# A change to a kernel

A Trainium2 kernel in raw Bass. Each change is traced through the code before it is run; then its result is given, and at the end why.

## The inputs

The reference program's inputs, by name, type and shape:

~~~text
x: float32 [32, 256, 256]
cond_2048: float32 [32, 512]
itok_S_0_1023: int32 [256]
mask_BxS_ff1: float32 [32, 256]
mask_BxS_ik0: int32 [32, 256]
L0_cond_W_ada: float32 [512, 768]
L0_cond_b_ada: float32 [768]
L0_cond_gamma: float32 [256]
L0_cond_beta: float32 [256]
L0_cond_W_in: float32 [256, 1024]
L0_cond_conv_w: float32 [512, 1, 4]
L0_cond_conv_b: float32 [512]
L0_cond_W_xp: float32 [512, 96]
L0_cond_W_dt: float32 [64, 512]
L0_cond_b_dt: float32 [512]
L0_cond_A_log: float32 [512, 16]
L0_cond_D_param: float32 [512]
L0_cond_W_out: float32 [512, 256]
L1_cond_norm_w: float32 [256]
L1_cond_norm_b: float32 [256]
L1_cond_q_w: float32 [256, 256]
L1_cond_q_b: float32 [256]
L1_cond_k_w: float32 [256, 256]
L1_cond_k_b: float32 [256]
L1_cond_v_w: float32 [256, 256]
L1_cond_v_b: float32 [256]
L1_cond_emb_w: float32 [512, 512]
L1_cond_emb_b: float32 [512]
L1_cond_sb_norm_w: float32 [256]
L1_cond_sb_norm_b: float32 [256]
L1_cond_out_w: float32 [256, 256]
L1_cond_out_b: float32 [256]
L2_cond_ln_g: float32 [256]
L2_cond_ln_b: float32 [256]
L2_cond_ada_w: float32 [768, 512]
L2_cond_ada_b: float32 [768]
L2_cond_in_proj_w: float32 [1024, 256]
L2_cond_conv_w: float32 [512, 4]
L2_cond_conv_b: float32 [512]
L2_cond_x_proj_w: float32 [96, 512]
L2_cond_dt_proj_w: float32 [512, 64]
L2_cond_dt_proj_b: float32 [512]
L2_cond_A_log: float32 [512, 16]
L2_cond_D_param: float32 [512]
L2_cond_out_proj_w: float32 [256, 512]
L3_cond_norm_scale: float32 [256]
L3_cond_norm_bias: float32 [256]
L3_cond_Wq: float32 [256, 256]
L3_cond_bq: float32 [256]
L3_cond_Wk: float32 [256, 256]
L3_cond_bk: float32 [256]
L3_cond_Wv: float32 [256, 256]
L3_cond_bv: float32 [256]
L3_cond_film_emb_W: float32 [512, 512]
L3_cond_film_emb_b: float32 [512]
L3_cond_film_norm_scale: float32 [256]
L3_cond_film_norm_bias: float32 [256]
L3_cond_film_out_W: float32 [256, 256]
L3_cond_film_out_b: float32 [256]
~~~

## The kernel

This version passes the check below. Parts that the changes do not touch are left out, as marked.

~~~python
from contextlib import ExitStack
import numpy as np
import concourse.bass as bass
from concourse import mybir
F32 = mybir.dt.float32
F32R = mybir.dt.float32r
I32 = mybir.dt.int32
ALU = mybir.AluOpType
ACT = mybir.ActivationFunctionType
X = mybir.AxisListType.X
P = 128
B, S, D = 32, 256, 256
GB = 2
NG = B // GB
T = GB * S
R = T // P
RB = S // P
DC = D // P
DI = 512
IC = DI // P
NS = 16
TAPS = 4
DTR = 64
H, DH = 16, 16
EPS = 1e-5
STEPS = 2 * NS
RING = 4
AHEAD = 2
PER = NS // 2
C_RING = 3
C_USES = [len(range(k, STEPS, C_RING)) for k in range(C_RING)]
PAIRS = H // 2
HP = PAIRS // 2
EXP_CAP = 1e18
COLS = {}
def _col(name, n):
    COLS[name] = (sum(w for _, w in COLS.values()), n)
# ... lines 38 to 44 left out
NCOL = sum(w for _, w in COLS.values())
ROWS = ["a_v_b", "a_out_b", "l_q_b", "l_v_b", "l_out_b"]
SITES = ["m0", "a", "m1", "l"]
MODW = 2560
SCALE_AT = {"m0": 256, "a": 768, "m1": 1280 + 256, "l": 2048}
SHIFT_AT = {"m0": 0, "a": 1024, "m1": 1280, "l": 2304}
GATE_AT = {"m0": 512, "m1": 1280 + 512}
class Piece:
    def __init__(self, sem, name, events, banks=()):
        self.name = name
        self.events = {e: list(v) for e, v in events.items() if v}
        self.sem = {e: sem(f"{name}_{e}") for e in self.events}
        self.where = {n: (e, k + 1) for e, v in self.events.items() for k, n in enumerate(v)}
        self.bank = dict(banks)
        self.made = {e: 0 for e in self.events}
    def of(self, name):
        return self.sem[self.where[name][0]]
    def upto(self, g, name):
        e, k = self.where[name]
        return g * len(self.events[e]) + k
    def next(self, name):
        e, _ = self.where[name]
        assert self.events[e][self.made[e] % len(self.events[e])] == name, (self.name, e, name)
        self.made[e] += 1
        return self.sem[e]
def front_piece(sem, name):
# ... lines 71 to 73 left out
        act.append(f"tap{m}")
        if m:
            act.append(f"u{m - 1}")
    act += [f"u{IC - 1}"] + [f"z{m}" for m in range(IC)] + ["xd", "bchi"]
    act += ["e0", "e1", "l0", "l1", "e2", "e3", "l2", "l3"]
    dve = ["st", "cur", "mv", "xh"] + [f"cv{m}_{s}" for m in range(IC) for s in (1, 2, 3)] + ["bclo"]
    dve += ["mn0", "mn1", "dt0", "dt1", "mn2", "mn3", "dt2", "dt3"]
    pool = ["var", "rstd"] + [f"dtx{m}" for m in range(IC)]
    uses = [("h0", 0), ("h1", 1)]
# ... lines 83 to 85 left out
def back_piece(sem, name, gather):
    if gather:
        ev = {"pe": ["y0", "y1", "g0", "g1"], "act": ["yo0", "yo1"]}
        uses = [("y0", 0), ("y1", 1), ("g0", 2), ("g1", 0)]
    else:
        ev = {"pe": ["g0", "g1"]}
        uses = [("g0", 0), ("g1", 1)]
    return Piece(sem, name, ev | {"dve": ["mul0", "mul1", "x0", "x1"]}, uses)
# ... lines 94 to 99 left out
        ps = range(z * HP, (z + 1) * HP)
# ... lines 101 to 121 left out
def linattn_piece(sem):
    pe = ["h0", "h1", "q", "k", "v", "qt", "kt", "at", "y", "h20", "h21", "out"]
    act = ["hc0", "hc1", "qe", "v_", "ke0", "ke1", "qtc", "ktc", "hc20", "hc21"]
    dve = ["st", "cur", "kcur", "mv", "kmask", "masked", "nmask", "xh", "qm", "qs", "kb0", "kb1", "km", "qsum", "qrec", "qn", "krec", "kn0", "kn1",
           "atm", "st2", "mv2", "xh2", "xo"]
    pool = ["var", "rstd", "var2", "rstd2"]
    uses = [("h", 0), ("q", 1), ("k", 2), ("v", 0), ("qt", 1),
            ("kt", 2), ("at", 0), ("y", 1), ("h2", 2), ("out", 0)]
    return Piece(sem, "linattn", {"pe": pe, "act": act, "dve": dve, "pool": pool}, uses)
def scan_piece(sem, name):
    pe, dve = ["zb0"], []
    for s in range(STEPS + 3):
        if s + 1 < STEPS:
            pe.append(f"zb{s + 1}")
        if 2 <= s < STEPS + 2:
            if (s - 2) % PER == 0:
                pe.append(f"du{(s - 2) // PER}")
            pe.append(f"red{s - 2}")
        if s < STEPS:
            dve.append(f"dbx{s}")
        if s >= PER + 2 and (s - 2) % PER == 0:
            dve.append(f"yg{(s - 2) // PER - 1}")
        if s < STEPS:
            dve.append(f"scan{s}")
    act = [f"exp{q}" for q in range(STEPS)]
    pool = [f"{what}{q}" for q in range(STEPS) for what in ("mul", "add")]
    return Piece(sem, name, {"pe": pe, "act": act, "dve": dve, "pool": pool})
FRONT_PH, REST_PH, BACK_PH, ATTN_PH, LIN_PH = 11, 2, 2, 28, 9
WEIGHT = {
# ... lines 151 to 159 left out
              1.6],
          "lin_a": [1, 1, 1, 1, 1, 1, 1, 1, 1],
          "lin_b": [1, 1, 1, 1, 1, 1, 1, 1, 1]}
AT = {"spread": 0.1, "reduce": 0.3, "restart": 0.5, "decay": 0.1, "scan": 0.33, "times_c": 0.05, "load": 0.2}
LAG = {"pe": 0.389, "act": 0.7, "dve": 0.9, "pool": 0.9, "sp": 0.9}
R_FREE = ["v_", "qlo", "klo", "rc0", "x31", "ye1", "x30", "rc4"]
SIDE = [("rest0", 0, 0), ("attn_b", -1, 0), ("back1", -2, 0), ("lin_a", -2, 0), ("front1", -1, 0),
        ("rest1", -1, 1), ("lin_b", -2, 1), ("keep", -1, 1), ("back0", 0, 1), ("attn_a", 0, 1), ("front0", 1, 1)]
SCAN = [("scan0", 0), ("scan1", -1)]
FIRST_IT, LAST_IT, LOOP_FROM, LOOP_TO = -1, NG + 1, 3, NG - 1
def alive(i, off):
    return not isinstance(i, int) or 0 <= i + off < NG
def before_side(i, at):
    while True:
        at -= 1
        if at < 0:
            at, i = len(SIDE) - 1, i - 1
        if isinstance(i, int) and i < FIRST_IT:
            return None
        if alive(i, SIDE[at][1]):
            return SIDE[at][0], i + SIDE[at][1]
def before_scan(i, at):
    while True:
        at -= 1
        if at < 0:
            at, i = 1, i - 1
        if isinstance(i, int) and i < FIRST_IT:
            return None
        if alive(i, SCAN[at][1]):
            return SCAN[at][0], i + SCAN[at][1]
def build(nc, a, out):
    ctx = ExitStack()
    with ctx:
        def sb(name, shape, dt=F32):
            return ctx.enter_context(nc.sbuf_tensor(name, shape, dt))
        def sem(name):
            return ctx.enter_context(nc.semaphore(name))
# ... lines 197 to 204 left out
        pick = sb("pick", [P, 2 * NS], F32R)
# ... lines 206 to 218 left out
        dt_ = sb("dt", [P, IC, T])
        dtx = [sb(f"dtx{l}", [P, IC, T]) for l in range(2)]
        sz = [sb(f"sz{l}", [P, IC, T]) for l in range(2)]
        bcr = [sb(f"bcr{l}", [P, T], F32R) for l in range(2)]
        da = [sb(f"da{k}", [P, 2, GB, S]) for k in range(AHEAD + 1)]
        hw = [sb(f"hw{k}", [P, 2, T]) for k in range(RING)]
        cs = [sb(f"cs{k}", [P, 2, T]) for k in range(C_RING)]
        x_b = sb("x_b", [P, R, D])
        x_c = sb("x_c", [P, R, D])
        gate = sb("gate", [P, GB, D])
# ... lines 229 to 231 left out
        mv = sb("mv", [P, R, 2])
        rstd = sb("rstd", [P, R])
        cur = sb("cur", [P, 2, DC, GB])
        xd = sb("xd", [DTR + 2 * NS, T])
# ... lines 236 to 257 left out
        qmx = rec[:, 0, :, :]
        qrs = rec[:, 1, :, :]
        ps = ctx.enter_context(nc.psum_tensor("ps", [P, 8, T], F32))
        zb = [ps[:, 2 * k:2 * k + 2, :] for k in range(2)]
        yps = ps[:, 4, :]
        side = [ps[:, 5 + k, :] for k in range(3)]
        gates_dram = nc.dram_tensor("gates_scratch", (2, B, D), F32, kind="Internal").ap()
        c_dram = nc.dram_tensor("c_scratch", (2, NS, T), F32, kind="Internal").ap()
        loaded = sem("loaded")
        c_out = [sem("c_rows0_out"), sem("c_rows1_out")]
        c_in = [[sem(f"c_slice{l}_{k}_in") for k in range(C_RING)] for l in range(2)]
        gates_out = sem("gates_out")
        xin = sem("xin")
# ... lines 271 to 276 left out
        fr = [front_piece(sem, "front0"), front_piece(sem, "front1")]
# ... lines 278 to 282 left out
        def flat(t, n):
            return t[:].rearrange("p a b -> p (a b)")[:, 0:n]
# ... lines 285 to 300 left out
        def col(name, k=0, n=1):
            at0, _ = COLS[name]
            return cols[:, at0 + k:at0 + k + n]
        def rowb(name):
            r = ROWS.index(name)
            return ones[32 * (r % 4):32 * (r % 4) + 1, :], rows[32 * (r % 4):32 * (r % 4) + 1, r // 4, :]
# ... lines 307 to 309 left out
        busy = {}
        def number(name, g):
            return {"keep": (kp, g), "rest0": (fr[0], g), "rest1": (fr[1], g), "front0": (fr[0], g), "front1": (fr[1], g), "back0": (bk[0], g), "back1": (bk[1], g),
                    "attn_a": (at, 2 * g), "attn_b": (at, 2 * g + 1), "lin_a": (li, 2 * g),
                    "lin_b": (li, 2 * g + 1), "scan0": (sc[0], g), "scan1": (sc[1], g)}[name]
        def after(eng, prev):
            if prev is not None:
                kind, n = number(*prev)
                for e, v in kind.events.items():
                    eng.wait_ge(kind.sem[e], (n + 1) * len(v))
        def u_is_free(eng, m):
            if busy["scan"] is not None:
                kind, n = number(*busy["scan"])
                eng.wait_ge(kind.of(f"du{m}"), kind.upto(n, f"du{m}"))
        def c_rows_are_out(eng, l, g):
            other = g - 2 if l == 0 else g + 1
            if alive(0, other) if isinstance(other, int) else True:
                eng.wait_ge(c_out[1 - l], 16 * other + 16)
            elif g > 0:
                eng.wait_ge(c_out[l], 16 * g)
        def loads_of_piece(act, kind, v, g, prev):
            if prev is not None and prev[0] in ("lin_a", "lin_b"):
                store_result(act, prev[1], 0 if prev[0] == "lin_a" else 1)
            if kind == "front" and v == 0:
                act.dma_start(xhat[:, :, :], xv[:, bass.ds(g * R, R), :]).then_inc(xin, 16)
            if kind == "back":
                for b in range(GB):
                    act.dma_start(gate[:, b, :], gates_dram[v, bass.ds(g * GB + b, 1), :].broadcast_to([P, D]))\
                       .then_inc(gin[v], 16)
                if v == 0:
                    act.dma_start(x_b[:, :, :], xv[:, bass.ds(g * R, R), :]).then_inc(xb_in, 16)
            if kind == "attn":
                act.dma_start(mrow[:, :], a["amask_row"][bass.ds(2 * g + v, 1), :]).then_inc(min_, 16)
            if kind == "lin":
                act.dma_start(kmrow[:, :], a["kmask_row"][bass.ds(2 * g + v, 1), :].broadcast_to([P, S]))\
                   .then_inc(kmin, 16)
        def store_result(act, g, b):
            act.dma_start(ov[:, bass.ds((GB * g + b) * RB, RB), :], x_c[:, RB * b:RB * (b + 1), :])\
               .then_inc(stored, 16)
        def ln_stats(dve, pc, n, src, tiles, tag="", also=None):
            for r in range(tiles):
                ins = nc.vector.bn_stats(stats[:, r, :], src(r))
            ins.then_inc(pc.next("st" + tag), 1)
            if also is not None:
                also()
            dve.wait_ge(pc.of("st" + tag), pc.upto(n, "st" + tag))
            nc.vector.tensor_copy(small[:, 7:8], one_col[:, 0:1])
            for r in range(tiles):
                ins = nc.vector.bn_aggr(mv[:, r, :], stats[:, r, :])
            ins.then_inc(pc.next("mv" + tag), 1)
        def ln_rstd(pool, pc, n, tiles, tag=""):
            pool.wait_ge(pc.of("mv" + tag), pc.upto(n, "mv" + tag))
            nc.gpsimd.tensor_tensor(rstd[:, 0:tiles], mv[:, 0:tiles, 1], eps[:, 0:tiles], ALU.add).then_inc(pc.next("var" + tag), 1)
            pool.wait_ge(pc.of("var" + tag), pc.upto(n, "var" + tag))
            nc.gpsimd.tensor_tensor(rstd[:, 0:tiles], rstd[:, 0:tiles], nhalf[:, 0:tiles], ALU.pow).then_inc(pc.next("rstd" + tag), 1)
        def ln_apply(dve, pc, n, src, tiles, tag=""):
            dve.wait_ge(pc.of("rstd" + tag), pc.upto(n, "rstd" + tag))
            for r in range(tiles):
                ins = nc.vector.tensor_scalar(xhat[:, r, :], src(r), mv[:, r, 0:1], rstd[:, r:r + 1],
                                              ALU.subtract, ALU.mult)
            ins.then_inc(pc.next("xh" + tag), 1)
        def front_tensor(pe, l, g, prev):
            pc = fr[l]
            after(pe, prev)
            yield
            yield
            pe.wait_ge(pc.of("xh"), pc.upto(g, "xh"))
            for c in range(DC):
                for b in range(GB):
# ... lines 379 to 402 left out
            for c in range(IC):
                ins = nc.tensor.matmul(side[pc.bank["xp"]][0:DTR + 2 * NS, :], w_xp[l][:, c, :], u[:, c, :],
                                       start=(c == 0), stop=(c == IC - 1))
            ins.then_inc(pc.next("xp"), 1)
            yield
            pe.wait_ge(pc.of("xd"), pc.upto(g, "xd"))
            for m in range(2):
                low_rank(l, m)
            yield
            yield
        def low_rank(l, m):
            pc = fr[l]
            nc.tensor.matmul(side[pc.bank[f"d{m}"]], w_dt[l][:, m * P:(m + 1) * P], xd[0:DTR, :],
                             start=True, stop=True).then_inc(pc.next(f"d{m}"), 1)
        def rest_tensor(pe, l, g, prev):
            pc = fr[l]
            pe.wait_ge(pc.of("bclo"), pc.upto(g, "bclo"))
            low_rank(l, 2)
            pe.wait_ge(pc.of("dt0"), pc.upto(g, "dt0"))
            low_rank(l, 3)
            yield
            yield
        def front_scalar(act, l, g, prev):
# ... lines 426 to 430 left out
            for c in range(DC):
                act.wait_ge(pc.of(f"h{c}"), pc.upto(g, f"h{c}"))
                if c == 0:
                    act.wait_ge(pc.of("cur"), pc.upto(g, "cur"))
                for b in range(GB):
                    ins = nc.scalar.activation(hT[:, c, b * S:(b + 1) * S],
# ... lines 437 to 440 left out
            def silu_u(m):
                act.wait_ge(pc.of(f"cv{m}_3"), pc.upto(g, f"cv{m}_3"))
                nc.scalar.activation(u[:, m, :], u[:, m, :], ACT.Silu).then_inc(pc.next(f"u{m}"), 1)
            for m in range(IC):
# ... lines 445 to 458 left out
                    yield
            yield
            act.wait_ge(pc.of("xp"), pc.upto(g, "xp"))
            c_rows_are_out(act, l, g)
            nc.scalar.activation(xd[:, :], side[pc.bank["xp"]][0:DTR + 2 * NS, :], ACT.Copy).then_inc(pc.next("xd"), 1)
            nc.scalar.activation(bcr[l][0:32, :], side[pc.bank["xp"]][DTR:DTR + 32, :], ACT.Copy).then_inc(pc.next("bchi"), 1)
            yield
            for m in range(2):
                exp_dt(act, l, g, m)
# ... lines 468 to 471 left out
        def exp_dt(act, l, g, m):
            pc = fr[l]
            act.wait_ge(pc.of(f"d{m}"), pc.upto(g, f"d{m}"))
            nc.scalar.activation(dt_[:, m, :], side[pc.bank[f"d{m}"]], ACT.Exp,
                                 bias=col(f"m{l}_b_dt", m)).then_inc(pc.next(f"e{m}"), 1)
        def ln_dt(act, l, g, m):
            pc = fr[l]
            act.wait_ge(pc.of(f"mn{m}"), pc.upto(g, f"mn{m}"))
            nc.scalar.activation(dt_[:, m, :], dt_[:, m, :], ACT.Ln, bias=one_col[:, 0:1])\
              .then_inc(pc.next(f"l{m}"), 1)
        def rest_scalar(act, l, g, prev):
            for m in (2, 3):
                exp_dt(act, l, g, m)
            yield
            for m in (2, 3):
                ln_dt(act, l, g, m)
            yield
        def front_vector(dve, l, g, prev):
# ... lines 490 to 499 left out
            for m in range(IC):
                bank = side[pc.bank[f"m{m}"]].rearrange("p (b s) -> p b s", b=GB)
                um = u[:, m, :].rearrange("p (b s) -> p b s", b=GB)
                for s in range(1, TAPS):
                    dve.wait_ge(pc.of(f"cv{m}_{s - 1}" if s > 1 else f"tap{m}"), pc.upto(g, f"cv{m}_{s - 1}" if s > 1 else f"tap{m}"))
                    nc.vector.scalar_tensor_tensor(
                        out=um[:, :, s:], in0=bank[:, :, 0:S - s], scalar=col(f"m{l}_conv_w", m * TAPS + TAPS - 1 - s),
                        in1=um[:, :, s:], op0=ALU.mult, op1=ALU.add).then_inc(pc.next(f"cv{m}_{s}"), 1)
                if m % 2:
                    yield
            yield
            yield
            yield
            dve.wait_ge(pc.of("bchi"), pc.upto(g, "bchi"))
            nc.vector.tensor_tensor(bcr[l][32:64, :], side[pc.bank["xp"]][DTR:DTR + 32, :],
                                              bcr[l][0:32, :], ALU.subtract).then_inc(pc.next("bclo"), 1)
            yield
            for m in range(2):
                cap(dve, l, g, m)
# ... lines 519 to 522 left out
        def cap(dve, l, g, m):
            pc = fr[l]
            dve.wait_ge(pc.of(f"e{m}"), pc.upto(g, f"e{m}"))
            nc.vector.tensor_scalar(dt_[:, m, :], dt_[:, m, :], EXP_CAP, None, ALU.min)\
              .then_inc(pc.next(f"mn{m}"), 1)
        def step_size(dve, l, g, m):
            pc = fr[l]
            dve.wait_ge(pc.of(f"l{m}"), pc.upto(g, f"l{m}"))
            nc.vector.scalar_tensor_tensor(
                out=dt_[:, m, :], in0=side[pc.bank[f"d{m}"]], scalar=col(f"m{l}_b_dt", m),
                in1=dt_[:, m, :], op0=ALU.add, op1=ALU.max).then_inc(pc.next(f"dt{m}"), 1)
        def rest_vector(dve, l, g, prev):
            for m in (2, 3):
                cap(dve, l, g, m)
            yield
            for m in (2, 3):
                step_size(dve, l, g, m)
            yield
        def front_pool(pool, l, g, prev):
            pc = fr[l]
            after(pool, prev)
            yield
            ln_rstd(pool, pc, g, R)
            for _ in range(FRONT_PH - 2):
                yield
            for m in range(2):
                times_u(pool, l, g, m)
            yield
        def times_u(pool, l, g, m):
            pc = fr[l]
            pool.wait_ge(pc.of(f"dt{m}"), pc.upto(g, f"dt{m}"))
            nc.gpsimd.tensor_tensor(dtx[l][:, m, :], dt_[:, m, :], u[:, m, :], ALU.mult)\
              .then_inc(pc.next(f"dtx{m}"), 1)
        def rest_pool(pool, l, g, prev):
            yield
            for m in (2, 3):
                times_u(pool, l, g, m)
            yield
        def copy_coef(pc, site, g):
            c0 = SITES.index(site) * 2 * DC
            nc.vector.tensor_copy(cur[:, :, :, :].rearrange("p a c b -> p (a c) b"),
                                            coef[:, c0:c0 + 2 * DC, bass.ds(g * GB, GB)]).then_inc(pc.next("cur"), 1)
        def reduce(pe, l, g, q):
            pc = sc[l]
            pe.wait_ge(pc.of(f"add{q}"), pc.upto(g, f"add{q}"))
            nc.tensor.matmul(yps, ident[:, :], hw[q % RING][:, 0, :], start=False, stop=(q % PER == PER - 1))\
              .then_inc(pc.next(f"red{q}"), 1)
        def scan_tensor(pe, l, g, before, follows):
            pc = sc[l]
            if before is not None:
                kind, n = number(*before)
            def spread(q):
                if q >= 2:
                    pe.wait_ge(pc.of(f"scan{q - 2}"), pc.upto(g, f"scan{q - 2}"))
                elif before is not None:
                    pe.wait_ge(kind.of(f"scan{STEPS + q - 2}"), kind.upto(n, f"scan{STEPS + q - 2}"))
                for k in range(2):
                    row = 2 * (q % PER) + k
                    ins = nc.tensor.matmul(zb[q % 2][:, k, :], pick[:, row:row + 1].broadcast_to([P, P]), bcr[l][:, :],
                                           start=True, stop=True)
                ins.then_inc(pc.next(f"zb{q}"), 1)
            def skip_term(m):
                if m:
                    pe.wait_ge(pc.of(f"yg{m - 1}"), pc.upto(g, f"yg{m - 1}"))
                elif before is not None:
                    pe.wait_ge(kind.of("yg3"), kind.upto(n, "yg3"))
                nc.tensor.matmul(yps, diag_d[:, l, m, :], u[:, m, :], start=True, stop=False)\
                  .then_inc(pc.next(f"du{m}"), 1)
            yield 0
            pe.wait_ge(fr[l].of("bchi"), fr[l].upto(g, "bchi"))
            pe.wait_ge(fr[l].of("bclo"), fr[l].upto(g, "bclo"))
            spread(0)
            for s in range(STEPS):
                if s + 1 < STEPS:
                    yield s + AT["spread"]
                    spread(s + 1)
                if s >= 2 and (s - 2) % PER == 0:
                    yield s + AT["restart"]
                    skip_term((s - 2) // PER)
# ... lines 602 to 608 left out
        def scan_scalar(act, l, g, before, follows):
            pc = sc[l]
            def decay(q):
                c = q // PER
                if q % PER == 0:
                    act.wait_ge(fr[l].of(f"dt{c}"), fr[l].upto(g, f"dt{c}"))
                if q > AHEAD:
                    act.wait_ge(pc.of(f"scan{q - AHEAD - 1}"), pc.upto(g, f"scan{q - AHEAD - 1}"))
                elif before is not None:
                    kind, n = number(*before)
                    last = f"scan{max(x for x in range(STEPS) if x % (AHEAD + 1) == q)}"
                    act.wait_ge(kind.of(last), kind.upto(n, last))
                for k in range(2):
                    at0 = c * NS + 2 * (q % PER) + k
                    ins = nc.scalar.activation(
                        da[q % (AHEAD + 1)][:, k, :, 1:S],
                        dt_[:, c, :].rearrange("p (b s) -> p b s", b=GB)[:, :, 1:S],
                        ACT.Exp, scale=a_neg[:, l, at0:at0 + 1])
                ins.then_inc(pc.next(f"exp{q}"), 1)
            yield 0
            for q in range(AHEAD):
                decay(q)
            for s in range(STEPS - AHEAD):
                yield s + AT["decay"]
                decay(s + AHEAD)
        def gated(dve, l, g, c):
            pc = sc[l]
            last = f"red{PER * (c + 1) - 1}"
            dve.wait_ge(pc.of(last), pc.upto(g, last))
            nc.vector.tensor_tensor(dtx[l][:, c, :], yps, sz[l][:, c, :], ALU.mult)\
              .then_inc(pc.next(f"yg{c}"), 1)
        def scan_vector(dve, l, g, before, follows):
            pc = sc[l]
            yield 0
            for s in range(STEPS):
                c, tile, z = s // PER, hw[s % RING], zb[s % 2]
                yield s
                if s % PER == 0:
                    dve.wait_ge(fr[l].of(f"dtx{c}"), fr[l].upto(g, f"dtx{c}"))
                dve.wait_ge(pc.of(f"zb{s}"), pc.upto(g, f"zb{s}"))
                nc.vector.tensor_tensor(z, dtx[l][:, c:c + 1, :].broadcast_to([P, 2, T]), z, ALU.mult)\
                  .then_inc(pc.next(f"dbx{s}"), 1)
                if s == 2 and follows:
                    gated(dve, 1 - l, before[1], IC - 1)
                if s >= PER + 2 and (s - 2) % PER == 0:
                    gated(dve, l, g, (s - 2) // PER - 1)
                yield s + AT["scan"]
                dve.wait_ge(pc.of(f"exp{s}"), pc.upto(g, f"exp{s}"))
                if s >= RING:
                    dve.wait_ge(pc.of(f"red{s - RING}"), pc.upto(g, f"red{s - RING}"))
                elif before is not None:
                    kind, k = number(*before)
                    dve.wait_ge(kind.of(f"red{STEPS + s - RING}"), kind.upto(k, f"red{STEPS + s - RING}"))
                dve.wait_ge(pc.of(f"dbx{s}"), pc.upto(g, f"dbx{s}"))
                nc.vector.tensor_tensor_scan(
                    tile[:, :, :].rearrange("p n t -> p (n t)"),
                    da[s % (AHEAD + 1)][:, :, :, :].rearrange("p n b s -> p (n b s)"),
                    z.rearrange("p n t -> p (n t)"), 0.0, ALU.mult, ALU.add).then_inc(pc.next(f"scan{s}"), 1)
        def c_slice(l, g, s):
            return c_in[l][s % C_RING], 16 * C_USES[s % C_RING] * g + 16 * (s // C_RING) + 16
        def times_c(pool, l, g, s):
            pc, tile = sc[l], hw[s % RING]
            pool.wait_ge(*c_slice(l, g, s))
            pool.wait_ge(pc.of(f"scan{s}"), pc.upto(g, f"scan{s}"))
            nc.gpsimd.tensor_tensor(tile[:, :, :], tile[:, :, :], cs[s % C_RING][:, :, :], ALU.mult)\
              .then_inc(pc.next(f"mul{s}"), 1)
            pool.wait_ge(pc.of(f"mul{s}"), pc.upto(g, f"mul{s}"))
            nc.gpsimd.tensor_tensor(tile[:, 0, :], tile[:, 0, :], tile[:, 1, :], ALU.add)\
              .then_inc(pc.next(f"add{s}"), 1)
        def scan_pool(pool, l, g, before, follows):
            yield 0
            if follows:
                times_c(pool, 1 - l, before[1], STEPS - 1)
            for s in range(1, STEPS):
                yield s + AT["times_c"]
                times_c(pool, l, g, s - 1)
        def scan_sync(sp, l, g, before, follows):
            pc = sc[l]
            yield 0
            for s in range(STEPS):
                yield s - C_RING + 1 + AT["load"]
                if s >= C_RING:
                    sp.wait_ge(pc.of(f"mul{s - C_RING}"), pc.upto(g, f"mul{s - C_RING}"))
                elif before is not None:
                    kind, n = number(*before)
                    last = f"mul{max(x for x in range(STEPS) if x % C_RING == s)}"
                    sp.wait_ge(kind.of(last), kind.upto(n, last))
                if s == 0:
                    sp.wait_ge(c_out[l], 16 * g + 16)
                rows_ = c_dram[l:l + 1, 2 * (s % PER):2 * (s % PER) + 2, :]
                sp.dma_start(cs[s % C_RING][:, :, :].rearrange("p n t -> p (n t)"),
                             rows_.rearrange("o n t -> o (n t)").broadcast_to([P, 2 * T]))\
                  .then_inc(c_in[l][s % C_RING], 16)
        def front_sync(sp, l, g, prev):
            pc = fr[l]
            for _ in range(FRONT_PH - 1):
                yield
            if not (isinstance(g, int) and g == 0):
                last = f"mul{STEPS - 1}"
                sp.wait_ge(sc[l].of(last), sc[l].upto(g - 1, last))
            sp.wait_ge(pc.of("xd"), pc.upto(g, "xd"))
            sp.dma_start(c_dram[l, :, :], xd[DTR + NS:DTR + 2 * NS, :])\
              .then_inc(c_out[l], 16)
            yield
        def back_tensor(pe, l, g, prev):
            pc = bk[l]
            after(pe, prev)
            pe.wait_ge(sc[l].of("yg3"), sc[l].upto(g, "yg3"))
            for b in range(GB):
                key = f"y{b}" if l == 0 else f"g{b}"
                for k in range(RB):
                    r = RB * b + k
                    for c in range(IC):
                        ins = nc.tensor.matmul(side[pc.bank[key]][:, k * D:(k + 1) * D],
                                               dtx[l][:, c, r * P:(r + 1) * P], w_out[l][:, c, :],
                                               start=(c == 0), stop=(c == IC - 1))
                ins.then_inc(pc.next(key), 1)
            yield
            if l == 0:
                for b in range(GB):
                    pe.wait_ge(pc.of(f"yo{b}"), pc.upto(g, f"yo{b}"))
                    for j in range(RB):
                        for k in range(RB):
                            ins = nc.tensor.matmul(side[pc.bank[f"g{b}"]][:, j * D:(j + 1) * D],
                                                   onehot[:, k, j * P:(j + 1) * P], xhat[:, RB * b + k, :],
                                                   start=(k == 0), stop=(k == RB - 1))
                    ins.then_inc(pc.next(f"g{b}"), 1)
            yield
        def back_scalar(act, l, g, prev):
            after(act, prev)
            loads_of_piece(act, "back", l, g, prev)
            if l == 0:
                pc = bk[l]
                for b in range(GB):
                    act.wait_ge(pc.of(f"y{b}"), pc.upto(g, f"y{b}"))
                    nc.scalar.activation(
                        xhat[:, RB * b:RB * (b + 1), :].rearrange("p r d -> p (r d)"),
                        side[pc.bank[f"y{b}"]], ACT.Copy).then_inc(pc.next(f"yo{b}"), 1)
            yield
            yield
        def back_vector(dve, l, g, prev):
# ... lines 750 to 754 left out
            for b in range(GB):
                dve.wait_ge(pc.of(f"g{b}"), pc.upto(g, f"g{b}"))
                nc.vector.tensor_tensor(
                    tmp[:, RB * b:RB * (b + 1), :],
                    side[pc.bank[f"g{b}"]].rearrange("p (r d) -> p r d", r=RB),
                    gate[:, b, :].unsqueeze(1).broadcast_to([P, RB, D]), ALU.mult).then_inc(pc.next(f"mul{b}"), 1)
            if l == 0:
                dve.wait_ge(xb_in, 16 * g + 16)
            for b in range(GB):
                dve.wait_ge(pc.of(f"mul{b}"), pc.upto(g, f"mul{b}"))
                rb = slice(RB * b, RB * (b + 1))
                nc.vector.tensor_tensor(x_res[l][:, rb, :], x_res[l][:, rb, :], tmp[:, rb, :], ALU.add).then_inc(pc.next(f"x{b}"), 1)
            yield
        def keep_scalar(act, l, g, prev):
            after(act, prev)
            loads_of_piece(act, "keep", l, g, prev)
            if not (isinstance(g, int) and g == 0):
                act.wait_ge(stored, 16 * GB * g)
            nc.scalar.activation(x_c[:, :, :].rearrange("p r d -> p (r d)"),
                                 x_b[:, :, :].rearrange("p r d -> p (r d)"), ACT.Copy).then_inc(kp.next("xc"), 1)
            yield
        def nothing(eng, l, g, prev):
            yield
        def tail_tensor(pe, pc, n, w, bias, bank_free):
            pe.wait_ge(pc.of("xh2"), pc.upto(n, "xh2"))
            pe.wait_ge(pc.of(bank_free[0]), pc.upto(n, bank_free[0]))
            transpose_rows(pc, "h2")
            yield
            pe.wait_ge(pc.of(bank_free[1]), pc.upto(n, bank_free[1]))
            bias_rows(pc, "out", bias)
            project_rows(pe, pc, n, "out", w, "hc2")
            yield
        def transpose_rows(pc, key):
            for c in range(DC):
                for k in range(RB):
                    ins = nc.tensor.transpose(side[pc.bank[key]][:, c * S + k * P:c * S + (k + 1) * P],
                                              xhat[:, k, c * P:(c + 1) * P], ident[:, :])
                ins.then_inc(pc.next(f"{key}{c}"), 1)
        def bias_rows(pc, key, bias):
            one, row = rowb(bias)
            nc.tensor.matmul(side[pc.bank[key]].rearrange("p (k d) -> p k d", k=RB), one,
                             row.unsqueeze(1).broadcast_to([1, RB, D]), start=True, stop=False,
                             skip_group_check=True)
        def project_rows(pe, pc, n, key, w, of):
            for c in range(DC):
                pe.wait_ge(pc.of(f"{of}{c}"), pc.upto(n, f"{of}{c}"))
                for k in range(RB):
                    ins = nc.tensor.matmul(side[pc.bank[key]][:, k * D:(k + 1) * D], hT[:, c, k * P:(k + 1) * P],
                                           w_att[w][:, c, :], start=False, stop=(c == DC - 1),
                                           skip_group_check=True)
            ins.then_inc(pc.next(key), 1)
        def project_channels(pe, pc, n, key, w):
            pe.wait_ge(pc.of("hc1"), pc.upto(n, "hc1"))
            for m in range(DC):
                for c in range(DC):
                    ins = nc.tensor.matmul(side[pc.bank[key]][:, m * S:(m + 1) * S],
                                           w_att[w][:, c, m * P:(m + 1) * P], hT[:, c, 0:S],
                                           start=(c == 0), stop=(c == DC - 1))
            ins.then_inc(pc.next(key), 1)
        def tail_scalar(act, pc, n, b):
            act.wait_ge(pc.of("h21"), pc.upto(n, "h21"))
            for c in range(DC):
                nc.scalar.activation(hT[:, c, 0:S], side[pc.bank["h2"]][:, c * S:(c + 1) * S], ACT.Silu,
                                     bias=cur[:, 1, c, b:b + 1], scale=cur[:, 0, c, b:b + 1])\
                  .then_inc(pc.next(f"hc2{c}"), 1)
# ... lines 820 to 982 left out
            def copies():
                copy_coef(pc, "a", g)
                nc.vector.tensor_copy(mcur[:, 0, :],
                                                amask[:, bass.ds(n, 1), :].rearrange("p o k -> p (o k)")).then_inc(pc.next("mcur"), 1)
# ... lines 987 to 1044 left out
        def attn_pool(pool, b, g, prev):
            pc, n = at, 2 * g + b
            after(pool, prev)
            yield
            ln_rstd(pool, pc, n, RB)
            for _ in range(ATTN_PH - 4):
                yield
            ln_rstd(pool, pc, n, RB, "2")
            yield
# ... lines 1054 to 1136 left out
            def copies():
                copy_coef(pc, "l", g)
                nc.vector.tensor_copy(mcur[:, 1, :],
                                                kmask_col[:, bass.ds(n, 1), :].rearrange("p o k -> p (o k)")).then_inc(pc.next("kcur"), 1)
# ... lines 1141 to 1196 left out
        def lin_pool(pool, b, g, prev):
            pc, n = li, 2 * g + b
            after(pool, prev)
            yield
            ln_rstd(pool, pc, n, RB)
            for _ in range(LIN_PH - 3):
                yield
            ln_rstd(pool, pc, n, RB, "2")
            yield
        ENG = {
# ... lines 1207 to 1212 left out
        END = 10 ** 6
        VARIANT = {"keep": ("keep", 0), "rest0": ("rest", 0), "rest1": ("rest", 1), "front0": ("front", 0), "front1": ("front", 1), "back0": ("back", 0), "back1": ("back", 1),
# ... lines 1215 to 1252 left out
        def all_iterations(eng, e):
            for i in range(FIRST_IT, LOOP_FROM):
                iteration(eng, e, i)
            with eng.Fori(LOOP_FROM, LOOP_TO) as i:
                iteration(eng, e, i)
            for i in range(LOOP_TO, LAST_IT + 1):
                iteration(eng, e, i)
        POOL_READY, ACT_READY, DVE_READY = 4, 3, 9
        block = ctx.enter_context(nc.Block())
        @block.sync
        def _(sp):
# ... lines 1264 to 1291 left out
            all_iterations(sp, "sp")
            sp.wait_ge(stored, 16 * GB * NG)
        @block.gpsimd
        def _(pool):
            k = [0]
            def step(ins):
                k[0] += 1
                ins.then_inc(p_pool, 1)
                pool.wait_ge(p_pool, k[0])
# ... lines 1301 to 1331 left out
        def _(act):
            act.wait_ge(loaded, total_loads[0])
            nc.scalar.activation(c_act, c_raw, ACT.Silu).then_inc(p_act, 1)
            for l in range(2):
                nc.scalar.activation(a_neg[:, l, :], col(f"m{l}_A_log", 0, IC * NS), ACT.Exp).then_inc(p_act, 1)
            act.wait_ge(p_dve, DVE_READY)
            act.wait_ge(gates_out, 32)
            all_iterations(act, "act")
            for e, v in li.events.items():
                act.wait_ge(li.sem[e], GB * NG * len(v))
            store_result(act, NG - 1, 1)
        @block.tensor
# ... lines 1344 to 1366 left out
        def _(dve):
# ... lines 1368 to 1399 left out
                                      (stack_f if v < 2 else stack_g)[:, (v % 2) * 512:(v % 2) * 512 + 512])
            nc.vector.tensor_copy(idx_f, idx_i[:, :])
            nc.vector.tensor_copy(iot_f[:, :], iot_i[:, :])
            for l in range(2):
                nc.vector.memset(bcr[l][:, :].bitcast(F32), 0.0)
            nc.vector.memset(nm[:, :].bitcast(F32), 0.0)
            nc.vector.memset(mb[:, :].bitcast(F32), 0.0).then_inc(p_dve, 1)
            dve.wait_ge(p_dve, 8)
# ... lines 1408 to 1415 left out
def kernel(**inputs):
# ... lines 1417 to 1420 left out
    def chunks(x):
        x = x.reshape(x.shape[0] // P, P, -1)
        return x.transpose(1, 0, 2).reshape(P, -1)
    L = {"m0": "L0_cond_", "m1": "L2_cond_"}
# ... lines 1425 to 1457 left out
    aps = {n: nc.dram_tensor(f"in_{n}", x.shape, mybir.dt.from_np(x.dtype), kind="ExternalInput").ap()
           for n, x in arrays.items()}
    out = nc.dram_tensor("out_0", (B, S, D), F32, kind="ExternalOutput").ap()
# ... lines 1461 to 1466 left out
~~~

## The check

Each version is built for the chip and then run in the instruction-level simulator with its race detector on. The run must end, and the outputs must be finite and agree with the reference within bounds. A version can fail by a data race, a semaphore race, a deadlock, NaN or inf, wrong values, a read of memory that it has not written, or a refusal by the build. The simulator fills memory that was never written with NaN and refuses most reads of bytes that still belong to an earlier tile. The race detector takes semaphore waits and drains, with what follows from them, as order. Queue order serves between TensorE's matmuls and transposes, except in the row-tile case below; on another engine it does not order a compute instruction's write after an earlier compute instruction's read, whatever the distance. It also counts as data races, when nothing orders them, two engines on one PSUM bank and 32-partition quadrant, reads included; two matmuls from different row tiles of one tiling mode into one bank and quadrant; and two Pool instructions in which different Q7 cores both read or both write the same 16 partitions, the cores being counted from each operand's start partition. A wait on an engine's compute instruction covers its earlier compute instructions. Most reads of SBUF or PSUM bytes last written under another tensor's name are refused, padding included.

## Change 1, to the kernel above

~~~diff
--- before.py
+++ after.py
@@ -27,7 +27,8 @@
 RING = 4
 AHEAD = 2
 PER = NS // 2
-C_RING = 3
+B_RING, C_RING = 2, 3
+B_USES = [len(range(k, STEPS, B_RING)) for k in range(B_RING)]
 C_USES = [len(range(k, STEPS, C_RING)) for k in range(C_RING)]
 PAIRS = H // 2
 HP = PAIRS // 2
@@ -74,9 +75,9 @@
         act.append(f"tap{m}")
         if m:
             act.append(f"u{m - 1}")
-    act += [f"u{IC - 1}"] + [f"z{m}" for m in range(IC)] + ["xd", "bchi"]
+    act += [f"u{IC - 1}"] + [f"z{m}" for m in range(IC)] + ["xd"]
     act += ["e0", "e1", "l0", "l1", "e2", "e3", "l2", "l3"]
-    dve = ["st", "cur", "mv", "xh"] + [f"cv{m}_{s}" for m in range(IC) for s in (1, 2, 3)] + ["bclo"]
+    dve = ["st", "cur", "mv", "xh"] + [f"cv{m}_{s}" for m in range(IC) for s in (1, 2, 3)]
     dve += ["mn0", "mn1", "dt0", "dt1", "mn2", "mn3", "dt2", "dt3"]
     pool = ["var", "rstd"] + [f"dtx{m}" for m in range(IC)]
     uses = [("h0", 0), ("h1", 1)]
@@ -129,10 +130,8 @@
             ("kt", 2), ("at", 0), ("y", 1), ("h2", 2), ("out", 0)]
     return Piece(sem, "linattn", {"pe": pe, "act": act, "dve": dve, "pool": pool}, uses)
 def scan_piece(sem, name):
-    pe, dve = ["zb0"], []
+    pe, act, dve = [], [], []
     for s in range(STEPS + 3):
-        if s + 1 < STEPS:
-            pe.append(f"zb{s + 1}")
         if 2 <= s < STEPS + 2:
             if (s - 2) % PER == 0:
                 pe.append(f"du{(s - 2) // PER}")
@@ -143,7 +142,13 @@
             dve.append(f"yg{(s - 2) // PER - 1}")
         if s < STEPS:
             dve.append(f"scan{s}")
-    act = [f"exp{q}" for q in range(STEPS)]
+    for s in range(STEPS):
+        if s == 0:
+            act += ["dxp0"] + [f"exp{q}" for q in range(AHEAD)]
+        if s + AHEAD < STEPS:
+            act.append(f"exp{s + AHEAD}")
+        if s % PER == PER - 1 and s + 1 < STEPS:
+            act.append(f"dxp{s // PER + 1}")
     pool = [f"{what}{q}" for q in range(STEPS) for what in ("mul", "add")]
     return Piece(sem, name, {"pe": pe, "act": act, "dve": dve, "pool": pool})
 FRONT_PH, REST_PH, BACK_PH, ATTN_PH, LIN_PH = 11, 2, 2, 28, 9
@@ -160,7 +165,7 @@
               1.6],
           "lin_a": [1, 1, 1, 1, 1, 1, 1, 1, 1],
           "lin_b": [1, 1, 1, 1, 1, 1, 1, 1, 1]}
-AT = {"spread": 0.1, "reduce": 0.3, "restart": 0.5, "decay": 0.1, "scan": 0.33, "times_c": 0.05, "load": 0.2}
+AT = {"reduce": 0.3, "restart": 0.5, "decay": 0.1, "scan": 0.33, "times_c": 0.05, "load": 0.2, "chunk": 0.5}
 LAG = {"pe": 0.389, "act": 0.7, "dve": 0.9, "pool": 0.9, "sp": 0.9}
 R_FREE = ["v_", "qlo", "klo", "rc0", "x31", "ye1", "x30", "rc4"]
 SIDE = [("rest0", 0, 0), ("attn_b", -1, 0), ("back1", -2, 0), ("lin_a", -2, 0), ("front1", -1, 0),
@@ -219,9 +224,9 @@
         dt_ = sb("dt", [P, IC, T])
         dtx = [sb(f"dtx{l}", [P, IC, T]) for l in range(2)]
         sz = [sb(f"sz{l}", [P, IC, T]) for l in range(2)]
-        bcr = [sb(f"bcr{l}", [P, T], F32R) for l in range(2)]
         da = [sb(f"da{k}", [P, 2, GB, S]) for k in range(AHEAD + 1)]
         hw = [sb(f"hw{k}", [P, 2, T]) for k in range(RING)]
+        bs = [sb(f"bs{k}", [P, 2, T]) for k in range(B_RING)]
         cs = [sb(f"cs{k}", [P, 2, T]) for k in range(C_RING)]
         x_b = sb("x_b", [P, R, D])
         x_c = sb("x_c", [P, R, D])
@@ -258,13 +263,15 @@
         qmx = rec[:, 0, :, :]
         qrs = rec[:, 1, :, :]
         ps = ctx.enter_context(nc.psum_tensor("ps", [P, 8, T], F32))
-        zb = [ps[:, 2 * k:2 * k + 2, :] for k in range(2)]
-        yps = ps[:, 4, :]
+        z = ps[:, 0:2, :]
+        dxp = ps[:, 2, :]
+        yps = ps[:, 3, :]
         side = [ps[:, 5 + k, :] for k in range(3)]
         gates_dram = nc.dram_tensor("gates_scratch", (2, B, D), F32, kind="Internal").ap()
-        c_dram = nc.dram_tensor("c_scratch", (2, NS, T), F32, kind="Internal").ap()
+        bc_dram = nc.dram_tensor("bc_scratch", (2, 2 * NS, T), F32, kind="Internal").ap()
         loaded = sem("loaded")
-        c_out = [sem("c_rows0_out"), sem("c_rows1_out")]
+        bc_out = [sem("bc_rows0_out"), sem("bc_rows1_out")]
+        b_in = [[sem(f"b_slice{l}_{k}_in") for k in range(B_RING)] for l in range(2)]
         c_in = [[sem(f"c_slice{l}_{k}_in") for k in range(C_RING)] for l in range(2)]
         gates_out = sem("gates_out")
         xin = sem("xin")
@@ -321,12 +328,12 @@
             if busy["scan"] is not None:
                 kind, n = number(*busy["scan"])
                 eng.wait_ge(kind.of(f"du{m}"), kind.upto(n, f"du{m}"))
-        def c_rows_are_out(eng, l, g):
+        def bc_rows_are_out(eng, l, g):
             other = g - 2 if l == 0 else g + 1
             if alive(0, other) if isinstance(other, int) else True:
-                eng.wait_ge(c_out[1 - l], 16 * other + 16)
+                eng.wait_ge(bc_out[1 - l], 16 * other + 16)
             elif g > 0:
-                eng.wait_ge(c_out[l], 16 * g)
+                eng.wait_ge(bc_out[l], 16 * g)
         def loads_of_piece(act, kind, v, g, prev):
             if prev is not None and prev[0] in ("lin_a", "lin_b"):
                 store_result(act, prev[1], 0 if prev[0] == "lin_a" else 1)
@@ -416,7 +423,7 @@
                              start=True, stop=True).then_inc(pc.next(f"d{m}"), 1)
         def rest_tensor(pe, l, g, prev):
             pc = fr[l]
-            pe.wait_ge(pc.of("bclo"), pc.upto(g, "bclo"))
+            pe.wait_ge(pc.of("xd"), pc.upto(g, "xd"))
             low_rank(l, 2)
             pe.wait_ge(pc.of("dt0"), pc.upto(g, "dt0"))
             low_rank(l, 3)
@@ -459,9 +466,8 @@
                     yield
             yield
             act.wait_ge(pc.of("xp"), pc.upto(g, "xp"))
-            c_rows_are_out(act, l, g)
+            bc_rows_are_out(act, l, g)
             nc.scalar.activation(xd[:, :], side[pc.bank["xp"]][0:DTR + 2 * NS, :], ACT.Copy).then_inc(pc.next("xd"), 1)
-            nc.scalar.activation(bcr[l][0:32, :], side[pc.bank["xp"]][DTR:DTR + 32, :], ACT.Copy).then_inc(pc.next("bchi"), 1)
             yield
             for m in range(2):
                 exp_dt(act, l, g, m)
@@ -510,9 +516,6 @@
             yield
             yield
             yield
-            dve.wait_ge(pc.of("bchi"), pc.upto(g, "bchi"))
-            nc.vector.tensor_tensor(bcr[l][32:64, :], side[pc.bank["xp"]][DTR:DTR + 32, :],
-                                              bcr[l][0:32, :], ALU.subtract).then_inc(pc.next("bclo"), 1)
             yield
             for m in range(2):
                 cap(dve, l, g, m)
@@ -571,16 +574,6 @@
             pc = sc[l]
             if before is not None:
                 kind, n = number(*before)
-            def spread(q):
-                if q >= 2:
-                    pe.wait_ge(pc.of(f"scan{q - 2}"), pc.upto(g, f"scan{q - 2}"))
-                elif before is not None:
-                    pe.wait_ge(kind.of(f"scan{STEPS + q - 2}"), kind.upto(n, f"scan{STEPS + q - 2}"))
-                for k in range(2):
-                    row = 2 * (q % PER) + k
-                    ins = nc.tensor.matmul(zb[q % 2][:, k, :], pick[:, row:row + 1].broadcast_to([P, P]), bcr[l][:, :],
-                                           start=True, stop=True)
-                ins.then_inc(pc.next(f"zb{q}"), 1)
             def skip_term(m):
                 if m:
                     pe.wait_ge(pc.of(f"yg{m - 1}"), pc.upto(g, f"yg{m - 1}"))
@@ -589,13 +582,7 @@
                 nc.tensor.matmul(yps, diag_d[:, l, m, :], u[:, m, :], start=True, stop=False)\
                   .then_inc(pc.next(f"du{m}"), 1)
             yield 0
-            pe.wait_ge(fr[l].of("bchi"), fr[l].upto(g, "bchi"))
-            pe.wait_ge(fr[l].of("bclo"), fr[l].upto(g, "bclo"))
-            spread(0)
             for s in range(STEPS):
-                if s + 1 < STEPS:
-                    yield s + AT["spread"]
-                    spread(s + 1)
                 if s >= 2 and (s - 2) % PER == 0:
                     yield s + AT["restart"]
                     skip_term((s - 2) // PER)
@@ -625,12 +612,25 @@
                         dt_[:, c, :].rearrange("p (b s) -> p b s", b=GB)[:, :, 1:S],
                         ACT.Exp, scale=a_neg[:, l, at0:at0 + 1])
                 ins.then_inc(pc.next(f"exp{q}"), 1)
+            def chunk_to_psum(c):
+                act.wait_ge(fr[l].of(f"dtx{c}"), fr[l].upto(g, f"dtx{c}"))
+                if c:
+                    act.wait_ge(pc.of(f"dbx{PER * c - 1}"), pc.upto(g, f"dbx{PER * c - 1}"))
+                elif before is not None:
+                    kind, n = number(*before)
+                    act.wait_ge(kind.of(f"dbx{STEPS - 1}"), kind.upto(n, f"dbx{STEPS - 1}"))
+                nc.scalar.activation(dxp, dtx[l][:, c, :], ACT.Copy).then_inc(pc.next(f"dxp{c}"), 1)
             yield 0
+            chunk_to_psum(0)
             for q in range(AHEAD):
                 decay(q)
-            for s in range(STEPS - AHEAD):
-                yield s + AT["decay"]
-                decay(s + AHEAD)
+            for s in range(STEPS):
+                if s + AHEAD < STEPS:
+                    yield s + AT["decay"]
+                    decay(s + AHEAD)
+                if s % PER == PER - 1 and s + 1 < STEPS:
+                    yield s + AT["chunk"]
+                    chunk_to_psum(s // PER + 1)
         def gated(dve, l, g, c):
             pc = sc[l]
             last = f"red{PER * (c + 1) - 1}"
@@ -641,12 +641,17 @@
             pc = sc[l]
             yield 0
             for s in range(STEPS):
-                c, tile, z = s // PER, hw[s % RING], zb[s % 2]
+                c, tile = s // PER, hw[s % RING]
                 yield s
                 if s % PER == 0:
-                    dve.wait_ge(fr[l].of(f"dtx{c}"), fr[l].upto(g, f"dtx{c}"))
-                dve.wait_ge(pc.of(f"zb{s}"), pc.upto(g, f"zb{s}"))
-                nc.vector.tensor_tensor(z, dtx[l][:, c:c + 1, :].broadcast_to([P, 2, T]), z, ALU.mult)\
+                    dve.wait_ge(pc.of(f"dxp{c}"), pc.upto(g, f"dxp{c}"))
+                dve.wait_ge(*b_slice(l, g, s))
+                if s:
+                    dve.wait_ge(pc.of(f"scan{s - 1}"), pc.upto(g, f"scan{s - 1}"))
+                elif before is not None:
+                    kind, k = number(*before)
+                    dve.wait_ge(kind.of(f"scan{STEPS - 1}"), kind.upto(k, f"scan{STEPS - 1}"))
+                nc.vector.tensor_tensor(z, dxp.unsqueeze(1).broadcast_to([P, 2, T]), bs[s % B_RING][:, :, :], ALU.mult)\
                   .then_inc(pc.next(f"dbx{s}"), 1)
                 if s == 2 and follows:
                     gated(dve, 1 - l, before[1], IC - 1)
@@ -664,6 +669,8 @@
                     tile[:, :, :].rearrange("p n t -> p (n t)"),
                     da[s % (AHEAD + 1)][:, :, :, :].rearrange("p n b s -> p (n b s)"),
                     z.rearrange("p n t -> p (n t)"), 0.0, ALU.mult, ALU.add).then_inc(pc.next(f"scan{s}"), 1)
+        def b_slice(l, g, s):
+            return b_in[l][s % B_RING], 16 * B_USES[s % B_RING] * g + 16 * (s // B_RING) + 16
         def c_slice(l, g, s):
             return c_in[l][s % C_RING], 16 * C_USES[s % C_RING] * g + 16 * (s // C_RING) + 16
         def times_c(pool, l, g, s):
@@ -684,21 +691,24 @@
                 times_c(pool, l, g, s - 1)
         def scan_sync(sp, l, g, before, follows):
             pc = sc[l]
+            def slice_in(tile, s, ring, row, done, sem_in):
+                used = f"{done}{s - ring}" if s >= ring else f"{done}{max(x for x in range(STEPS) if x % ring == s)}"
+                if s >= ring:
+                    sp.wait_ge(pc.of(used), pc.upto(g, used))
+                elif before is not None:
+                    kind, n = number(*before)
+                    sp.wait_ge(kind.of(used), kind.upto(n, used))
+                if s == 0:
+                    sp.wait_ge(bc_out[l], 16 * g + 16)
+                at0 = row + 2 * (s % PER)
+                sp.dma_start(tile[:, :, :].rearrange("p n t -> p (n t)"),
+                             bc_dram[l:l + 1, at0:at0 + 2, :].rearrange("o n t -> o (n t)").broadcast_to([P, 2 * T]))\
+                  .then_inc(sem_in[l][s % ring], 16)
             yield 0
             for s in range(STEPS):
-                yield s - C_RING + 1 + AT["load"]
-                if s >= C_RING:
-                    sp.wait_ge(pc.of(f"mul{s - C_RING}"), pc.upto(g, f"mul{s - C_RING}"))
-                elif before is not None:
-                    kind, n = number(*before)
-                    last = f"mul{max(x for x in range(STEPS) if x % C_RING == s)}"
-                    sp.wait_ge(kind.of(last), kind.upto(n, last))
-                if s == 0:
-                    sp.wait_ge(c_out[l], 16 * g + 16)
-                rows_ = c_dram[l:l + 1, 2 * (s % PER):2 * (s % PER) + 2, :]
-                sp.dma_start(cs[s % C_RING][:, :, :].rearrange("p n t -> p (n t)"),
-                             rows_.rearrange("o n t -> o (n t)").broadcast_to([P, 2 * T]))\
-                  .then_inc(c_in[l][s % C_RING], 16)
+                yield s - B_RING + 1 + AT["load"]
+                slice_in(bs[s % B_RING], s, B_RING, 0, "dbx", b_in)
+                slice_in(cs[s % C_RING], s, C_RING, NS, "mul", c_in)
         def front_sync(sp, l, g, prev):
             pc = fr[l]
             for _ in range(FRONT_PH - 1):
@@ -707,8 +717,7 @@
                 last = f"mul{STEPS - 1}"
                 sp.wait_ge(sc[l].of(last), sc[l].upto(g - 1, last))
             sp.wait_ge(pc.of("xd"), pc.upto(g, "xd"))
-            sp.dma_start(c_dram[l, :, :], xd[DTR + NS:DTR + 2 * NS, :])\
-              .then_inc(c_out[l], 16)
+            sp.dma_start(bc_dram[l, :, :], xd[DTR:DTR + 2 * NS, :]).then_inc(bc_out[l], 16)
             yield
         def back_tensor(pe, l, g, prev):
             pc = bk[l]
@@ -1400,8 +1409,6 @@
                                       (stack_f if v < 2 else stack_g)[:, (v % 2) * 512:(v % 2) * 512 + 512])
             nc.vector.tensor_copy(idx_f, idx_i[:, :])
             nc.vector.tensor_copy(iot_f[:, :], iot_i[:, :])
-            for l in range(2):
-                nc.vector.memset(bcr[l][:, :].bitcast(F32), 0.0)
             nc.vector.memset(nm[:, :].bitcast(F32), 0.0)
             nc.vector.memset(mb[:, :].bitcast(F32), 0.0).then_inc(p_dve, 1)
             dve.wait_ge(p_dve, 8)
~~~

### Trace

1. Hunks in order.
 - Constants: `B_RING, C_RING = 2, 3`, new `B_USES`.
 - Front piece: events `bchi`, `bclo` dropped.
 - Scan piece: `zb*` dropped, `dxp0..3` added to ACT.
 - `AT`: "spread" out, "chunk" in.
 - SBUF: two `bcr` out, two `bs` [P,2,T] in.
 - PSUM: `z` banks 0-1 (single), `dxp` bank 2, `yps` moves from bank 4 to bank 3.
 - DRAM: `bc_dram` has 32 rows per layer; sems `bc_out`, `b_in`.
 - `rest_tensor` waits `xd`, not `bclo`; the `bchi`/`bclo` instructions go.
 - `scan_tensor`: `spread` and its waits go.
 - `scan_scalar`: `chunk_to_psum`. `scan_vector`: product from `dxp` and `bs`. `scan_sync`: `slice_in` twice per step. `front_sync`: 32 rows out. DVE prologue: `bcr` memsets go.

2. Event lists against calls. ACT list: dxp0, exp0, exp1, exp2 (s=0), exp3, ..., at s=7 exp9 then dxp1, at s=23 exp25 then dxp3; from s=30 nothing. Code: `chunk_to_psum(0)`, two `decay`, then per s `decay(s + AHEAD)` and, at s%8==7 with s<31, the chunk. Times s+0.1 then s+0.5, the same order. PE list: du0, red0, red1, ..., du1 before red8: the old list without zb. DVE list unchanged. The `next` assertion holds on the printed lines; the reduce calls inside `scan_tensor` are left out.

3. `bs` ring. Load s into slot s%2 waits `dbx{s-2}`; for s=0 and 1 of a later scan it waits dbx30 and dbx31 of `before` (max x with x%2==s). The reader waits `b_slice`. B_USES = [16,16]. For g=0: s=0 needs 16 on slot 0, s=1 needs 16 on slot 1, s=2 needs 32, s=30 needs 256; g=1, s=0 needs 272. Could two loads on one semaphore be in flight together? Load s+2 is issued only after dbx s, whose engine has already waited for load s; layers have separate semaphores. The Trainium skill's warning on two DMAs sharing a semaphore (DMA page) is respected.

4. DRAM rows. `xd[DTR:DTR + 2 * NS]` is partitions 64..95: B in rows 0..15, C in 16..31. Loads use `row + 2 * (s % PER)`, width 2: B rows 0..15 with row=0, C rows 16..31 with row=NS. The old `pick` selected rows 2*(q%PER)+k of the same first 16 (hi plus lo), so the values agree, now without the split. Rewriting `bc_dram[l]` waits `mul31` of group g-1. Does that cover the B reads? mul31 follows scan31, then dbx31, and DVE waited for every B slice beforehand. C is covered by Pool's own waits. The read side waits `bc_out[l]` at 16g+16 at s=0, ahead of all later loads on SP. All of DRAM is ordered.

5. `dxp`, bank 2. ACT writes chunk 0 after `dtx0` and after dbx31 of the previous scan; chunk 1 after dbx7, chunk 3 after dbx23. DVE waits `dxp{c}` at s = 0, 8, 16, 24. So read and write of the bank alternate under semaphores, and no other printed user has bank 2. Writer and dtype: ACT into PSUM, fp32, allowed.

6. The product. `z` is the output (PSUM, fp32), `dxp` the one PSUM tensor input, `bs` in SBUF. The Trainium skill's PSUM page lets a VectorE instruction take at most one tensor input from PSUM; this keeps to it. `dxp.unsqueeze(1).broadcast_to([P, 2, T])` has the shape of `z` and of the slot. With `z` single: dbx s waits `scan{s-1}`, scan s waits `dbx{s}`, and the first dbx of a scan waits scan31 of `before`. DVE alone touches banks 0-1, with a semaphore each way.

7. `gated` overwrites `dtx[l][:, c, :]`, which ACT now reads. Can the write pass ACT's read? `gated` waits red of step 8c+7; that follows scan and dbx of the step, and DVE itself waited `dxp{c}`. Ordered. `sz`, written by ACT in the front, was ordered for DVE by `bchi`; a `dxp{c}` wait covers all earlier ACT compute instructions, so it still is.

8. Removed `bclo` wait. It guarded the xp bank: DVE and ACT read it for `bcr`. The one reader printed now is the `xd` copy, and low_rank(l, 2) waits `xd`. The bank table of `front_piece` is left out, but the set of readers only shrank. low_rank(l, 3) keeps its dt0 wait.

9. Removed PE waits on `bchi` and scan q-2. What rested on them?
 - `skip_term` reads `u`: PE already read all of `u` for xp earlier in its own stream (its waits are in left-out lines).
 - `dt_` rewritten by `exp_dt` in rest, m=3, needs exp31 of the previous scan finished. PE no longer brings scan31. ACT itself waits in the next scan's first `decay`s: q=0 on scan30, q=1 on scan31, and scan31 waited exp31. These stand at `yield 0`. For a front's m=0 and 1, the chain d0, xp, u3, tap3, du3, yg2, red23 reaches exp23. Exact interleaving by `iteration` is left out; the ACT waits themselves are unchanged.
 - `u` rewritten by a tap after Pool read it: du3 follows add23, which follows Pool's earlier `dtx3` in queue order.

10. `yps` bank 3: du0 waits yg3 of `before`, du m waits yg m-1, `gated` waits red. The bank move changes nothing in this, and bank 4 falls idle.

11. Deadlock trial. SP per step: bs s (waits dbx s-2), then cs s (waits mul s-3). dbx s needs bs s, scan s-1, dxp. Middle trip s=8: bs8 behind dbx6, cs7 behind mul4; dbx8 behind dxp1, which waits dbx7 and `dtx1`; exp8 and exp9 were issued at 6.1 and 7.1. No arrow points forward. Scan boundary: bs0 after dbx30, cs0 after mul30, bs1 after dbx31, cs1 after mul31 (Pool, first thing in the next scan), then bs2 after dbx0. mul31 needs scan31 and C slice 31, whose load SP issued before bs0, so it closes.

12. ACT now blocks on `dtx{c}`. For c=2 at 15.5: dtx2 follows dt2, and `decay(16)` at 14.1 already waits dt2 on ACT, so rest's ACT part is earlier. For c=0, `decay(0)` waits dt0 in the same spot; dtx0 adds Pool, fed by dt0. Could a tap waiting du2 sit between exp17 (15.1) and dxp2 (15.5)? du2 stands at 18.5, so such a placement would already stall the old code by steps; placement is in left-out lines.

13. SP and the front. `front_sync` still needs `xd`, which stands some phases earlier on ACT. Slice loads now run one step ahead rather than two for C; loads for s are issued at s-0.8, and everything `xd` needs from DVE lies at or before its own time, whose slices are in. The first load of a scan is now yielded at -0.8 instead of -1.8, still behind the `front_sync` that feeds `bc_out`.

14. Space and leftovers. `bs` adds 8 KiB per partition, `bcr` frees 4 KiB: growth of 4 KiB; the total cannot be formed. Four `b_in` semaphores are added. The memsets removed carried no increment; the chained one on `mb` stays. `xd` is overwritten only after `bc_out`, as `bc_rows_are_out` keeps the same indices. All names removed are absent from the printed remainder.

15. Weighing. No printed line gives a race, stale read or cycle. The riskiest new access is ACT's write into `dxp` while DVE still multiplies from that bank; `act.wait_ge(pc.of(f"dbx{PER * c - 1}"), ...)`, with the dbx31 wait across scans, closes it. What stays open is the unseen interleaving in `iteration` (a cycle) and the 4 KiB of SBUF. The version is expected to pass.

Verdict before the run: it passes the check (chance of passing: 80 in 100).

### Result

The version passed the check. It also gave the right result on a Trainium2 chip.

## Why change 1 passed

A near version failed with a data race:

~~~text
RaceCondition: Single-core race (core 0)
WRITE(ps) without proper synchronization with prior op READ(ps) which is DVE instruction #82, but this WRITE is only synchronized with DVE instructions through #81.
Prior Instruction I-13216 : DVE TensorScalarPtr wait:S[scan0_dve]>=1 out=[dt.float32@hw0_set:[[1024, 128], [1, 1024]]] in=[dt.float32@da0_set:[[1024, 128], [1, 1024]], 0, dt.float32@ps_set:[[4096, 128], [1, 1024]]] op0=AluOpType.mult reverse0=False op1=AluOpType.add reverse1=False apply_transpose=False is_tensor_scalar_addr=False is_scalar_tensor_tensor=True is_tensor_tensor_scan=True negate_second_output=False  update:S[scan0_dve]++1
[cut]
~~~

From that version to this one:

~~~diff
--- before.py
+++ after.py
@@ -647,4 +647,9 @@
                     dve.wait_ge(pc.of(f"dxp{c}"), pc.upto(g, f"dxp{c}"))
                 dve.wait_ge(*b_slice(l, g, s))
+                if s:
+                    dve.wait_ge(pc.of(f"scan{s - 1}"), pc.upto(g, f"scan{s - 1}"))
+                elif before is not None:
+                    kind, k = number(*before)
+                    dve.wait_ge(kind.of(f"scan{STEPS - 1}"), kind.upto(k, f"scan{STEPS - 1}"))
                 nc.vector.tensor_tensor(z, dxp.unsqueeze(1).broadcast_to([P, 2, T]), bs[s % B_RING][:, :, :], ALU.mult)\
                   .then_inc(pc.next(f"dbx{s}"), 1)
~~~

The easiest place to break was the single `z = ps[:, 0:2, :]`. Every step's product writes it and every step's scan reads it, both on DVE. The check states the deciding rule: outside TensorE, queue order does not order a compute instruction's write after an earlier compute instruction's read. The message applies it.

The line that keeps it right is `dve.wait_ge(pc.of(f"scan{s - 1}"), ...)`. For the first product of a later scan it is `dve.wait_ge(kind.of(f"scan{STEPS - 1}"), ...)`.

The near version lacks both waits. Its message names the reader: DVE #82, with `hw0_set`, `da0_set`, a 1024-element read of `ps_set`, a wait for `scan0_dve` at 1 (the count of dbx0 in the first group) and an increment of `scan0_dve`, so the scan at s = 0. The unordered write is not named; likely it is the product at s = 1. #81 is then likely dbx0, covered by the wait on `dbx{s}` before the scan. The new `b_slice` wait cannot help, since the load for s = 1 waits for no scan at s = 0.

The passing kernel also multiplied into PSUM, but alternated `zb[s % 2]`. Its product waited on `zb{s}`, and `spread` waited on `scan{q - 2}` first, so the order came through PE. Change 1 removed that chain. Whether the near version goes wrong on a chip is not run.

The trace in hindsight. Step 6 decided it: it paired "dbx s waits `scan{s-1}`, scan s waits `dbx{s}`" and added the wait across scans. The near version shows that the first of these is needed; step 15 ranked the `dxp` write as riskier instead. Steps 9 and 12 leaned on left-out lines: the `u_is_free` calls, the place of `dtx3` on Pool, and a guess that no tap waiting on du2 falls between exp17 and dxp2. Step 14 left the SBUF total open. The result settles that the 4 KiB of growth fits and that the unseen interleaving neither deadlocks nor races in the checked run.

To carry over. When a double-buffered PSUM tile becomes one tile that the same VectorE queue writes and reads, list the waits removed with the old producer. Check that each write is still ordered after the previous read, by a wait that covers it or an explicit drain, including the first write of the next scan.
